# A change to a kernel

A Trainium2 kernel in raw Bass. Each change is traced through the code before it is run; then its result is given, and at the end why.

## The inputs

The reference program's inputs, by name, type and shape:

~~~text
x: float32 [4, 256, 128]
ctx_1024: float32 [4, 256, 128]
fside_1xSxS2_0: float32 [1, 256, 256]
fside_SxS2_0: float32 [256, 256]
mask_Bx1xSxS2_ik1: int32 [4, 1, 256, 256]
mask_BxS2_bk0: bool [4, 256]
g_xattn: float32 [4]
g_ffn: float32 [4]
L0_xattn_adj: float32 [256, 256]
L0_xattn_Wq: float32 [128, 128]
L0_xattn_bq: float32 [128]
L0_xattn_Wk: float32 [128, 128]
L0_xattn_bk: float32 [128]
L0_xattn_Wv: float32 [128, 128]
L0_xattn_bv: float32 [128]
L0_xattn_Wo: float32 [128, 128]
L0_xattn_bo: float32 [128]
L0_ffn_weight: float32 [128, 128]
L0_ffn_bias: float32 [128]
L1_xattn_in_proj_w: float32 [384, 128]
L1_xattn_in_proj_b: float32 [384]
L1_xattn_out_proj_w: float32 [128, 128]
L1_xattn_out_proj_b: float32 [128]
L1_ffn_w_r1: float32 [128, 32]
L1_ffn_b_r1: float32 [32]
L1_ffn_w_r2: float32 [32, 8]
L1_ffn_b_r2: float32 [8]
L1_ffn_w_h1: float32 [128, 32]
L1_ffn_b_h1: float32 [32]
L1_ffn_w_h2: float32 [32, 1]
L1_ffn_b_h2: float32 [1]
L1_ffn_expert_w1: float32 [8, 256, 64]
L1_ffn_expert_b1: float32 [8, 64]
L1_ffn_expert_w2: float32 [8, 64, 384]
L1_ffn_expert_b2: float32 [8, 384]
L1_ffn_w_s1: float32 [256, 64]
L1_ffn_b_s1: float32 [64]
L1_ffn_w_s2: float32 [64, 384]
L1_ffn_b_s2: float32 [384]
L1_ffn_shared_weight: float32 []
L1_ffn_w_f1: float32 [128, 256]
L1_ffn_b_f1: float32 [256]
L1_ffn_w_f2: float32 [256, 128]
L1_ffn_b_f2: float32 [128]
L1_ffn_integration_weight: float32 [128]
L1_ffn_mu: float32 [128]
L2_xattn_Wq: float32 [128, 128]
L2_xattn_bq: float32 [128]
L2_xattn_Wk: float32 [128, 128]
L2_xattn_bk: float32 [128]
L2_xattn_Wv: float32 [128, 128]
L2_xattn_bv: float32 [128]
L2_xattn_Wo: float32 [128, 128]
L2_xattn_bo: float32 [128]
L2_ffn_w_gate: int32 [384, 128]
L2_ffn_w_up: int32 [384, 128]
L2_ffn_w_down: int32 [128, 384]
L3_xattn_Wq: float32 [128, 512]
L3_xattn_Wkv: float32 [128, 1024]
L3_xattn_Wout: float32 [512, 128]
L3_xattn_gm: float32 [128]
L3_xattn_bm: float32 [128]
L3_xattn_gl: float32 [128]
L3_xattn_bl: float32 [128]
L3_ffn_w_gate: float32 [128, 8]
L3_ffn_c_fc: float32 [8, 128, 384]
L3_ffn_c_proj: float32 [8, 192, 128]
~~~

## The kernel

This version passes the check below. Parts that the changes do not touch are left out, as marked.

~~~python
from contextlib import ExitStack
import concourse.bass as bass
from concourse import mybir
P = 128
B, S, D = 4, 256, 128
TOK = B * S
NT = TOK // P
TPB = S // P
NC = TOK // 512
H16, DH = 16, 8
PAD = 32
HG = P // PAD
NG = H16 // HG
PW = NG * P
VW = H16 * DH + PAD - DH
NE = 8
HID1 = 64
HID2 = 384
FF3 = 384
FA = FF3 // 2
F2 = FA - P
H8, DH8 = 8, 64
IN3 = H8 * DH8
CAP = 512
EPS = 1e-5
BIG = 3.0e38
CLAMP = 20.0
DT = 0.1
FU = 2 * (NE + 1) * TOK // 512
LG = 16
UNITS = 64
# ... lines 32 to 36 left out
ALU = mybir.AluOpType
ACT = mybir.ActivationFunctionType
AX = mybir.AxisListType
def columns():
    at, table = 0, {}
    def put(name, width):
        nonlocal at
        table[name] = (at, width)
        at += width
# ... lines 46 to 78 left out
COL, NCOL = columns()
EDGES = [0, COL["wk1"][0], COL["wr1"][0], COL["wq3"][0], COL["wg"][0], NCOL]
# ... lines 81 to 87 left out
LAG, PV_T, OTR_T, SEL_T, OUT_T = 3, 8, 9, 13, 27
PT_SLOTS = 7
PIECES = [(0, S), (S, 2 * S), (2 * S, 4 * S)]
QK_AT = [2, 9, 12]
def program(nc, x_in, ctx_in, ctxT_in, w_in, adj_in, mask_in, pad_in, wint_in, out):
    with ExitStack() as stack:
        def sb(name, shape, dt=F32):
            return stack.enter_context(nc.sbuf_tensor(name, shape, dt))
        def sem(name):
            return stack.enter_context(nc.semaphore(name))
        bank = [stack.enter_context(nc.psum_tensor(f"bank{i}", [P, 512], F32)) for i in range(8)]
        W = sb("W", [P, NCOL])
        X = sb("X", [P, NT, D])
        XN = sb("XN", [P, NT, D])
        XT = sb("XT", [P, TOK])
        CT = sb("CT", [P, TOK])
        ADJ = sb("ADJ", [P, 3, TPB, S])
        PADW = sb("PADW", [P, B * S // 4], I32)
        PADM = PADW[:, :].bitcast(U8).rearrange("p (b k) -> p b k", b=B)
        ADJM = sb("ADJM", [P, B, TPB, S])
        WINT = sb("WINT", [P, 3, HID2], I32)
        ARENA = sb("ARENA", [P, 20480])
        RING = sb("RING", [P, 14, 512])
        small = sb("small", [P, 848])
        NMX = sb("NMX", [P, 2 * UNITS])
        SUMS = sb("SUMS", [P, 2 * UNITS])
        def w(name, a=0, b=None, rows=P, row0=0):
            at, width = COL[name]
            return W[row0:row0 + rows, at + a:at + (width if b is None else b)]
        def col(name, i=0, rows=P):
            at = COL["cols"][0] + CI[name][0] + i
            return W[0:rows, at:at + 1]
        ident = w("ident")
        ones_row = w("ones", rows=1)
        MASK = ARENA[:, 12288:14336].bitcast(I32).rearrange("p (b q k) -> p b q k", b=B, q=TPB)
        ROWS = w("expert_row").bitcast(BF16)
        GATE = small[:, 0:8]
        BQS = small[:, 8:11]
        NANQ, NANB = small[:, 20:28], small[:, 28:32]
        STAT = small[:, 32:80].rearrange("p (t s) -> p t s", t=NT)
        MV = small[:, 80:96].rearrange("p (t s) -> p t s", t=NT)
        RSTD = small[:, 96:104]
        VE = small[:, 104:112]
        HALF = small[:, 112:120]
        AMAX = small[:, 120:122]
        AMAXR = small[:, 122:124]
        SCL = small[:, 124:126]
        UNS = small[:, 128:129]
        SWC = small[:, 130:131]
        SWI = small[:, 131:132]
        LOG = small[:, 140:204].rearrange("p (t e) -> p t e", t=NT)
        EXPL = small[:, 204:268].rearrange("p (t e) -> p t e", t=NT)
        SEL = small[:, 268:332].rearrange("p (t e) -> p t e", t=NT)
        SELB = small[:, 332:396].rearrange("p (t e) -> p t e", t=NT)
        WT8 = small[:, 396:460].rearrange("p (t e) -> p t e", t=NT)
        DEN = small[:, 468:476]
        RDEN = small[:, 476:484]
        RDEN3 = RDEN.rearrange("p (t o) -> p t o", o=1)
        NML = small[:, 484:492].rearrange("p (t o) -> p t o", o=1)
        IDXF = small[:, 492:508].rearrange("p (t k) -> p t k", t=NT)
        IWH = small[:, 536:537]
        BH2H = small[:, 535:536]
        QS = ARENA[:, 0:8192].bitcast(BF16).rearrange("p (h t) -> p h t", h=H16)
        KS = ARENA[:, 8192:12288].bitcast(BF16).rearrange("p (j t) -> p j t", j=H16 // 2)
        V = ARENA[:, 14336:14336 + NT * VW].rearrange("p (t f) -> p t f", t=NT)
        KF, QF = ARENA[:, 15616:16640], ARENA[:, 16640:17664]
        KP = ARENA[:, 17664:19200].bitcast(BF16).rearrange("p (w t) -> p w t", w=3)
        KFS = [KF, ARENA[:, 19200:20224], ARENA[:, 12288:13312]]
        QP = RING[:, 0:3, :].rearrange("p a b -> p (a b)").bitcast(BF16).rearrange("p (w t) -> p w t", w=3)
        BOR = small[0:1, 720:848]
# ... lines 158 to 160 left out
        OTR = XT[:, 0:2 * S].rearrange("p (s q) -> p s q", s=2)
        OTN = XN[:, :, :].rearrange("p t d -> p (t d)").rearrange("p (g q) -> p g q", g=4)
        CX = RING[:, 8:10, :].rearrange("p a (t d) -> p (a t) d", d=D)
        XQ = ARENA[:, 17664:18176].bitcast(BF16)
        W8Q = ARENA[:, 18176:18240].bitcast(BF16)
        HIDR = ARENA[:, 0:5120].rearrange("p (e t) -> p e t", e=5)
        WE2P = ARENA[:, 5120:5120 + (NE + 1) * 3 * D].rearrange("p (e f) -> p e f", e=NE + 1)
        NERR = ARENA[:, 8576:9600]
        VEL = ARENA[:, 9600:10624]
        GACC = ARENA[:, 10624:11648]
        BACC = ARENA[:, 11648:12672]
        INT1 = ARENA[:, 12672:13696]
        SLOTS = [RING[:, i, :] for i in range(12)] + [ARENA[:, 13696 + 512 * i:14208 + 512 * i] for i in range(13)]
        RH = ARENA[:, 0:1024]
        WROW = RING[:, 12, :].bitcast(BF16)
        WBF = small[:, 540:572].bitcast(BF16).rearrange("p (t e) -> p t e", t=NT)
        BE2H = small[:, 508:535]
        XNF = XN[:, :, :].rearrange("p t d -> p (t d)")
        SG = ARENA[:, 0:3072].rearrange("p (h t) -> p h t", h=3)
        HU = ARENA[:, 3072:6144].rearrange("p (h t) -> p h t", h=3)
        WINF = ARENA[:, 6144:6144 + 3 * HID2].rearrange("p (k h) -> p k h", k=3)
        ACC = ARENA[:, 0:1024].rearrange("p (t d) -> p t d", t=NT)
        HE = ARENA[:, 1024:1024 + 2 * 1536].rearrange("p (s t) -> p s t", s=2)
        def SP_OF(u):
            return SLOTS[u % 9]
        def GT_OF(u):
            return SLOTS[9 + u % 8]
        def AT_OF(u):
            return SLOTS[17 + u % 8]
        def SBANK(n):
            return bank[(0, 1, 7)[n % 3]]
        def TBANK(n):
            return bank[(2, 3, 5)[n % 3]]
        def S_OF(n):
            return RING[:, n % 3, :].rearrange("p (q k) -> p q k", q=2)
        def P_OF(n):
            return RING[:, 3 + n % 4, :]
        def PT_OF(n):
            return RING[:, 7 + n % PT_SLOTS, :]
        def LP_OF(u):
            return RING[:, u % 6, :]
        LPT = RING[:, 6:14, :].rearrange("p a b -> p (a b)").rearrange("p (r h k q) -> p r h k q", r=2, h=2, k=4)
        def LPT_OF(G, h2):
            return LPT[:, G % 2, h2, :, :]
        def LBC_OF(G):
            return XT[:, G % 2 * S:G % 2 * S + S]
# ... lines 207 to 214 left out
        s_out = sem("s_out")
# ... lines 216 to 222 left out
        s_fa, s_ea = sem("s_fa"), sem("s_ea")
        s_fb, s_eb = sem("s_fb"), sem("s_eb")
        s_fd, s_ed = sem("s_fd"), sem("s_ed")
# ... lines 226 to 240 left out
        s_x = sem("s_x")
# ... lines 242 to 246 left out
        s_sel = sem("s_sel")
# ... lines 248 to 257 left out
        s_int = sem("s_int")
        s_win = sem("s_win")
        s_fw = sem("s_fw")
        l_s, l_max, l_exp = sem("l_s"), sem("l_max"), sem("l_exp")
        l_t, l_te, l_to = sem("l_t"), sem("l_te"), sem("l_to")
        l_rs, l_pv, l_bc, l_on = sem("l_rs"), sem("l_pv"), sem("l_bc"), sem("l_on")
        l_o, l_x = sem("l_o"), sem("l_x")
        scratch = [nc.dram_tensor(f"scratch{i}", (H16 * 6 * DH, TOK), BF16, kind="Internal").ap() for i in range(6)]
        block = stack.enter_context(nc.Block())
        class Ring:
            def __init__(self, banks, full, empty, full0=0, empty0=0):
                self.banks, self.full, self.empty, self.n = banks, full, empty, 0
                self.full0, self.empty0 = full0, empty0
            def fill(self, eng):
                k = len(self.banks)
                if self.n >= k:
                    eng.wait_ge(self.empty, self.empty0 + self.n - k + 1)
                self.n += 1
                return bank[self.banks[(self.n - 1) % k]]
            def take(self, eng):
                self.n += 1
                eng.wait_ge(self.full, self.full0 + self.n)
                return bank[self.banks[(self.n - 1) % len(self.banks)]]
        def rings():
            return (Ring((6, 7), s_fa, s_ea), Ring((4, 5), s_fb, s_eb),
                    Ring((2, 3), s_fk, s_ek), Ring((0, 1), s_fd, s_ed))
        class WeightRing(Ring):
            def fill(self, eng):
                if self.n >= 2:
                    k = self.n - 2
                    eng.wait_ge(self.empty, k // NE * (NE + 1) + k % NE + 1)
                self.n += 1
                return bank[self.banks[(self.n - 1) % 2]]
        def weight_ring():
            return WeightRing((4, 5), s_fw, s_t1)
        def loop_rings(ra, rb):
            return Ring((6,), s_fa, s_ea, ra.n, ra.n), Ring((4,), s_fb, s_eb, rb.n, rb.n)
        def half(c):
            return slice(c * 512, (c + 1) * 512)
        @block.sync
        def _(sp):
            sp.dma_start(X[:, :, :], x_in).then_inc(s_ldx, 16)
            sp.dma_start(W[:, 0:EDGES[1]], w_in[:, 0:EDGES[1]]).then_inc(s_ld[0], 16)
            sp.dma_start(CT[:, :], ctxT_in).then_inc(s_ldc, 16)
            sp.dma_start(ADJ[:, :, :, :], adj_in).then_inc(s_ldm, 16)
            sp.dma_start(MASK, mask_in).then_inc(s_ldm, 16)
            sp.dma_start(PADW[:, :], pad_in).then_inc(s_ldm, 16)
            sp.dma_start(W[:, EDGES[1]:EDGES[2]], w_in[:, EDGES[1]:EDGES[2]]).then_inc(s_ld[1], 16)
            def write(side, parts, slots, cut, ready, n_ready, written):
                rows = scratch[side].rearrange("(h i d) t -> i h d t", h=H16, i=6)
                for part in range(3):
                    sp.wait_ge(ready, n_ready + part + 1)
                    for i in slots[part]:
                        sp.dma_start(rows[i][:, :, cut], parts[:, part, cut]).then_inc(written, 16)
            def read(side, dst, cut, written, n_written, done):
                sp.wait_ge(written, n_written)
                rows = scratch[side].rearrange("(j e r) t -> e r j t", e=2, r=6 * DH)
                for e in range(2):
                    sp.dma_start(dst(e)[:, :, cut], rows[e][:, :, cut]).then_inc(done, 16)
            def write_keys(a):
                write(a, KP, ((0, 1, 2), (3, 4), (5,)), slice(0, TOK), s_kp, 3 * a, s_kw)
            def read_keys(a):
                read(a, lambda e: KS[64 * e:64 * e + 48, :, :], slice(0, TOK), s_kw, 96 * (a + 1), s_ks)
            def queries(a):
                for k in range(len(PIECES) + 1):
                    if k < len(PIECES):
                        write(3 + a, QP, ((0, 3, 5), (1, 4), (2,)), slice(*PIECES[k]), s_qp,
                              3 * (len(PIECES) * a + k), s_qw[k])
                    if k >= 1:
                        read(3 + a, lambda e: QS[64 * e:64 * e + 48, e::2, :], slice(*PIECES[k - 1]), s_qw[k - 1],
                             96 * (a + 1), s_qs[k - 1])
            write_keys(0)
            sp.wait_ge(s_zero, 1)
            read_keys(0)
            queries(0)
            for i in range(2, 5):
                sp.dma_start(W[:, EDGES[i]:EDGES[i + 1]], w_in[:, EDGES[i]:EDGES[i + 1]]).then_inc(s_ld[i], 16)
            sp.dma_start(WINT[:, :, :], wint_in).then_inc(s_ldw, 16)
            write_keys(1)
            write_keys(2)
            sp.wait_ge(s_s, UNITS)
            read_keys(1)
            queries(1)
            sp.wait_ge(s_zero, 2)
            read_keys(2)
            queries(2)
            sp.wait_ge(s_var, 9)
            sp.dma_start(CX, ctx_in).then_inc(s_ldcx, 16)
            for t in range(NT):
                sp.wait_ge(s_x, t + 1)
                sp.dma_start(out[:, t, :], X[:, t, :]).then_inc(s_out, 16)
            sp.wait_ge(s_out, 16 * NT)
        @block.gpsimd
        def _(pool):
            n_link, n_ln = [0], [0]
            def link(ins):
                n_link[0] += 1
                ins.then_inc(s_pool, 1)
                pool.wait_ge(s_pool, n_link[0])
            def root(a=0, b=NT):
                n_ln[0] += 1
                pool.wait_ge(s_var, n_ln[0])
                nc.gpsimd.tensor_tensor(RSTD[:, a:b], VE[:, a:b], HALF[:, a:b], ALU.pow).then_inc(s_rstd, 1)
            def roots():
                root(0, TPB)
                root(TPB, NT)
            def masks(a):
                if a > 0:
                    pool.wait_ge(s_max, 2 * UNITS * a)
                for b in range(B):
                    for q in range(TPB):
# ... lines 369 to 377 left out
                        nc.gpsimd.tensor_tensor(ADJM[:, b, q, :], ADJM[:, b, q, :], ADJ[:, a, q, :],
                                                ALU.add).then_inc(s_adjm, 1)
            def clear_queries():
                link(nc.gpsimd.memset(ARENA[:, 0:8192], 0.0))
            def clear_rest():
                link(nc.gpsimd.memset(ARENA[:, 8192:12288], 0.0))
                nc.gpsimd.memset(ARENA[:, 14336:14336 + NT * VW], 0.0).then_inc(s_zero, 1)
            def key_parts(a, step):
                K = KFS[a]
# ... lines 387 to 395 left out
                if step == 3:
                    pool.wait_ge(s_kp, 3 * a + 2)
                    nc.gpsimd.tensor_tensor(KP[:, 2, :], K, KP[:, 1, :], ALU.subtract).then_inc(s_kp, 1)
            clear_queries()
            clear_rest()
            pool.wait_ge(s_kp, 1)
            nc.gpsimd.tensor_tensor(KF, KF, KP[:, 0, :], ALU.subtract).then_inc(s_kr, 1)
            pool.wait_ge(s_kp, 2)
            nc.gpsimd.tensor_tensor(KP[:, 2, :], KF, KP[:, 1, :], ALU.subtract).then_inc(s_kp, 1)
            pool.wait_ge(s_set, 1)
            roots()
# ... lines 407 to 450 left out
        def _(act):
            ra, rb, rk, rd = rings()
            def empty_xt(cuts=[(0, 512), (512, 1024)]):
                for a, b in cuts:
                    nc.scalar.activation(XT[:, a:b], ra.take(act)[:, 0:b - a], ACT.Copy).then_inc(s_ea, 1)
            def keys(a):
                for c in range(NC):
                    nc.scalar.activation(KFS[a][:, half(c)], rk.take(act)[:, :], ACT.Identity,
                                         bias=col(f"bk{a}")).then_inc(s_ek, 1)
            def latents():
                for G in range(LG + 2):
# ... lines 462 to 469 left out
                    if G >= 2:
                        H = G - 2
# ... lines 472 to 475 left out
                    if 1 <= G < LG + 1:
                        E = G - 1
# ... lines 478 to 485 left out
            def attention(a):
# ... lines 487 to 540 left out
                for t in range(UNITS + OTR_T):
# ... lines 542 to 558 left out
                    if t >= OTR_T and (t - OTR_T) % 4 == 0 and (t - OTR_T) // 4 < UNITS // 4:
                        g = (t - OTR_T) // 4
                        G = base // 4 + g
# ... lines 562 to 581 left out
            for c in range(NC):
                nc.scalar.activation(WROW[:, half(c)], ra.take(act)[:, :], ACT.Copy).then_inc(s_ea, 1)
            r3 = Ring((6, 7, 3), s_fa, s_ea, ra.n, ra.n)
            def hidden(c, pairs):
                for j in pairs:
                    rows = P if j < 4 else HID1
                    nc.scalar.activation(HIDR[0:rows, j, half(c)], r3.take(act)[0:rows, :], ACT.Gelu,
                                         bias=col("be1", j, rows=rows)).then_inc(s_ea, 1)
            def refine(c):
                for j, (name, i, rows) in enumerate((("bh1", 0, 32), ("bf1", 0, P), ("bf1", 1, P))):
                    nc.scalar.activation(HIDR[0:rows, j, half(c)], r3.take(act)[0:rows, :], ACT.Gelu,
                                         bias=col(name, i, rows=rows)).then_inc(s_ea, 1)
            def halting(c):
                nc.scalar.activation(HIDR[:, 3, half(c)], r3.take(act)[:, :], ACT.Tanh, bias=BH2H,
                                     scale=0.5).then_inc(s_ea, 1)
                nc.scalar.activation(HIDR[:, 4, half(c)], r3.take(act)[:, :], ACT.Identity,
                                     bias=col("bf2")).then_inc(s_ea, 1)
            def exponentials(i):
                for u in range(3 * i, 3 * i + 3):
                    act.wait_ge(s_mn, u + 1)
                    nc.scalar.activation(SP_OF(u), SP_OF(u), ACT.Exp).then_inc(s_ex, 1)
# ... lines 603 to 635 left out
            for h in range(3):
                for c in range(NC):
                    nc.scalar.activation(SG[:, h, half(c)], ra.take(act)[:, :], ACT.Silu).then_inc(s_ea, 1)
            attention(3)
            empty_xt()
            act.wait_ge(s_log, 2)
            nc.scalar.activation(EXPL, EXPL, ACT.Exp).then_inc(s_el, 1)
            for k in range(3 * NE):
                src = ra.take(act)
                if k >= 2:
                    act.wait_ge(s_ed, HU_AT + k - 1)
                nc.scalar.activation(RING[:, k % 2, :], src[:, :], ACT.Silu).then_inc(s_ea, 1)
        @block.tensor
        def _(pe):
            ra, rb, rk, rd = rings()
            n_xn = [0]
            def product(ring, terms, sem_full, cols=None):
                bk = ring.fill(pe)
                for i, (lhsT, rhs) in enumerate(terms):
                    m = lhsT.shape[-1]
                    mm = nc.tensor.matmul(bk[0:m, 0:rhs.shape[-1]], lhsT, rhs, start=(i == 0),
                                          stop=(i == len(terms) - 1))
                mm.then_inc(sem_full, 1)
            def turn(src, t0=0, t1=NT):
                for t in range(t0, t1):
                    if (t - t0) % 4 == 0:
                        bk = ra.fill(pe)
                    pe.wait_ge(s_xn, NT * n_xn[0] + t + 1)
                    i = (t - t0) % 4
                    mm = nc.tensor.transpose(bk[:, i * P:(i + 1) * P], src[:, t, :], ident)
                    if i == 3 or t == t1 - 1:
                        mm.then_inc(s_fa, 1)
                if t1 == NT:
                    n_xn[0] += 1
            def keys(a):
                for c in range(NC):
                    product(rk, [(w(f"wk{a}"), CT[:, half(c)])], s_fk)
            def latents():
                for G in range(LG + 2):
                    if G < LG:
                        b, g = G // 4, G % 4
                        for j in range(4):
# ... lines 678 to 680 left out
                            nc.tensor.matmul(bank[j][:, :], QT3[r:r + 64, g, q:q + P], KT3[r:r + 64, g, b, :],
                                             start=True, stop=True).then_inc(l_s, 1)
                    if G >= 2:
                        H = G - 2
# ... lines 685 to 703 left out
                    if 1 <= G < LG + 1:
                        E = G - 1
# ... lines 706 to 724 left out
            def attention(a):
# ... lines 726 to 771 left out
                for t in range(UNITS + SEL_T):
# ... lines 773 to 804 left out
                    if k >= 0 and k % 4 <= 1 and k // 4 < UNITS // 4:
                        G, part = k // 4, k % 4
                        GG = base // 4 + G
# ... lines 808 to 821 left out
                    if t >= SEL_T and (t - SEL_T) % 4 == 0 and (t - SEL_T) // 4 < UNITS // 4:
                        G = (t - SEL_T) // 4
# ... lines 824 to 879 left out
            def hidden(p, j):
                it, c = divmod(p, NC)
                if it == 1 and j == 0:
                    pe.wait_ge(s_int, c + 1)
                a, b = j * P, min((j + 1) * P, (NE + 1) * HID1)
                terms = [(w("we1x", a, b), (INT1 if it else XT)[:, half(c)])]
                if it == 1:
                    terms.append((w("we1v", a, b), VEL[:, half(c)]))
                product(r3, terms, s_fa)
            def control(u, part):
                p, e = divmod(u, NE + 1)
                return WE2P[:, e, part * D:(part + 1) * D], HIDR[:, e // 2, half(p % NC)]
            def betas(i):
                for u in range(3 * i, 3 * i + 3):
                    if u >= 3:
                        pe.wait_ge(s_bm, u - 2)
                    nc.tensor.matmul(bank[u % 3][:, :], *control(u, 1), start=True, stop=True).then_inc(s_fs, 1)
            def weight(u):
                e = u % (NE + 1)
                if e < NE:
                    product(rw, [(ROWS[:, e * P:(e + 1) * P], WROW[:, half(u // (NE + 1) % NC)])], s_fw)
            def refine(p, j):
                if j == 0:
                    pe.wait_ge(s_xnext, p + 1)
                lhsT = w("wh1") if j == 0 else w("wf1", (j - 1) * P, j * P)
                product(r3, [(lhsT, GACC[:, half(p % NC)])], s_fa)
            def sigma(u, part):
                product(r3, [control(u, part)], s_fa)
            def refined(p, n):
                c = p % NC
                pe.wait_ge(s_ea, n)
                product(r3, [(w("wh2", rows=32), HIDR[0:32, 0, half(c)])], s_fa)
                product(r3, [(w("wf2", f * P, (f + 1) * P), HIDR[:, 1 + f, half(c)]) for f in range(2)], s_fa)
# ... lines 913 to 956 left out
            for t in range(NT):
                if t == 4:
                    pe.wait_ge(s_int, 4)
                bk = rb.fill(pe)
                nc.tensor.transpose(bk[:, 0:P], INT1[:, t * P:(t + 1) * P], ident).then_inc(s_fb, 1)
            pe.wait_ge(s_ld[3], 16)
            attention(2)
# ... lines 964 to 966 left out
            for h in range(3):
                for c in range(NC):
                    product(ra, [(WINF[:, 0, h * P:(h + 1) * P], XT[:, half(c)])], s_fa)
                    product(rd, [(WINF[:, 1, h * P:(h + 1) * P], XT[:, half(c)])], s_fd)
            pe.wait_ge(s_ed, rd.n)
            for t in range(NT):
                product(rb, [(HU[:, h, t * P:(t + 1) * P], WINF[:, 2, h * P:(h + 1) * P]) for h in range(3)], s_fb)
# ... lines 974 to 978 left out
            for t in range(NT):
                mm = nc.tensor.matmul(bk[:, t * NE:(t + 1) * NE], XT[:, t * P:(t + 1) * P], w("wg"),
                                      start=True, stop=True)
            mm.then_inc(s_fb, 1)
            for e in range(NE + 1):
                if e < NE:
                    f = e * FF3
                    for c in range(NC):
                        product(ra, [(w("wfc", f, f + P), XT[:, half(c)])], s_fa)
                        product(rd, [(w("wfc", f + P, f + 2 * P), XT[:, half(c)])], s_fd)
                    f += 2 * P
                    for ring, full in ((ra, s_fa), (rd, s_fd)):
                        bk = ring.fill(pe)
                        for c in range(NC):
                            mm = nc.tensor.matmul(bk[F2 * c:F2 * c + F2, :], w("wfc", f, f + F2), XT[:, half(c)],
                                                  start=True, stop=True)
                        mm.then_inc(full, 1)
                        f += F2
                if e == 1:
                    pe.wait_ge(s_sel, 2)
                    bk = rb.fill(pe)
                    chosen = SEL.rearrange("p t e -> p (t e)")
                    nc.tensor.matmul(bk[:, 0:NT * NE], w("before"), chosen, start=True, stop=False)
                    for d in range(1, NT):
                        mm = nc.tensor.matmul(bk[:, d * NE:NT * NE], w("ones"), chosen[:, 0:(NT - d) * NE],
                                              start=False, stop=(d == NT - 1))
                    mm.then_inc(s_fb, 1)
                if e >= 1:
                    p = e - 1
                    pe.wait_ge(s_ed, rd.n - (3 if e < NE else 0))
                    for t in range(NT):
                        c, r = t // 4, F2 * (t // 4)
                        f = TOK + (t % 4) * P
                        product(rb, [(HE[:, p % 2, t * P:(t + 1) * P], w("wpj", 2 * p * D, (2 * p + 1) * D)),
                                     (HE[r:r + F2, p % 2, f:f + P],
                                      w("wpj", (2 * p + 1) * D, (2 * p + 2) * D, rows=F2, row0=r))], s_fb)
        @block.vector
        def _(dve):
            ra, rb, rk, rd = rings()
            n_link, n_ln, n_xn = [0], [0], [0]
            def chain(ins):
                n_link[0] += 1
                ins.then_inc(s_dve, 1)
            def settle():
                dve.wait_ge(s_dve, n_link[0])
            def link(ins):
                chain(ins)
                settle()
            def layernorm(src, dst, last=True, cuts=((0, NT),)):
                for a, b in cuts:
                    for t in range(a, b):
# ... lines 1030 to 1033 left out
                    settle()
                    nc.vector.tensor_scalar(VE[:, a:b], MV[:, a:b, 1], EPS, None, ALU.add).then_inc(s_var, 1)
                for a, b in cuts:
                    n_ln[0] += 1
# ... lines 1038 to 1046 left out
                settle()
            def residual(block_no, t, src, done=s_eb):
                nc.vector.scalar_tensor_tensor(X[:, t, :], src, GATE[:, block_no:block_no + 1], X[:, t, :],
                                               ALU.mult, ALU.add).then_inc(done, 1)
            def written():
                dve.wait_ge(s_eb, rb.n)
            def mask_terms():
                dve.wait_ge(s_ldm, 48)
                link(nc.vector.tensor_scalar(ADJM[:, :, :, :], MASK, 0, -BIG, ALU.is_equal, ALU.mult))
                chain(nc.vector.tensor_reduce(NANQ, ADJM[:, :, :, :].rearrange("p b q k -> p (b q) k"), AX.X, ALU.max))
                chain(nc.vector.tensor_reduce(NANB, PADM[:, :, :], AX.X, ALU.min))
                settle()
                chain(nc.vector.tensor_scalar(NANQ, NANQ, 1e9, 0.0, ALU.mult, ALU.mult))
                link(nc.vector.tensor_scalar(NANB, NANB, BIG, 1e9, ALU.mult, ALU.mult))
                nc.vector.tensor_scalar(NANB, NANB, 0.0, None, ALU.mult).then_inc(s_set, 1)
            def latents():
                for G in range(LG + 2):
                    if G < LG:
                        for j in range(4):
                            u = 4 * G + j
                            dve.wait_ge(l_s, u + 1)
                            nc.vector.tensor_reduce(NMX[:, u:u + 1], bank[j][:, :], AX.X, ALU.max,
                                                    negate=True).then_inc(l_max, 1)
                    E, H = G - 1, G - 2
                    for j in (0, 2):
# ... lines 1072 to 1095 left out
            def attention(a):
# ... lines 1097 to 1122 left out
                for t in range(UNITS + SEL_T):
# ... lines 1124 to 1142 left out
                    if t >= 6 and (t - 6) % 4 == 0 and (t - 6) // 4 < UNITS // 4:
                        G = (t - 6) // 4
                        dve.wait_ge(s_exp, 2 * (base + 4 * G + 4))
                        nc.vector.reciprocal(SUMS[:, 8 * G:8 * G + 8], SUMS[:, 8 * G:8 * G + 8]).then_inc(s_rs, 1)
                    if t >= SEL_T and (t - SEL_T) % 4 == 0 and (t - SEL_T) // 4 < UNITS // 4:
                        G = (t - SEL_T) // 4
                        GG = base // 4 + G
# ... lines 1150 to 1162 left out
            def logits():
                src = rb.take(dve)
                nc.vector.tensor_copy(LOG.rearrange("p t e -> p (t e)"), src[:, 0:NT * NE]).then_inc(s_eb, 1)
                dve.wait_ge(s_eb, rb.n)
                link(nc.vector.tensor_reduce(NML[:, :, 0], LOG, AX.X, ALU.max, negate=True))
                nc.vector.tensor_tensor(EXPL, LOG, NML.to_broadcast([P, NT, NE]), ALU.add).then_inc(s_log, 1)
            def top2():
                for t in range(NT):
                    chain(nc.vector.max(MAX8[:, t, :], LOG[:, t, :]))
                settle()
                for t in range(NT):
                    chain(nc.vector.max_index(IDX8[:, t, :], MAX8[:, t, :], LOG[:, t, :]))
                settle()
                link(nc.vector.tensor_copy(IDXF, IDX8[:, :, 0:2]))
                iota = w("iota").rearrange("p (o e) -> p o e", o=1).to_broadcast([P, NT, NE])
                for k, sel in enumerate((SEL, SELB)):
                    chain(nc.vector.tensor_tensor(sel, iota, IDXF[:, :, k:k + 1].to_broadcast([P, NT, NE]),
                                                  ALU.is_equal))
                settle()
                nc.vector.tensor_tensor(SEL, SEL, SELB, ALU.add).then_inc(s_sel, 1)
# ... lines 1183 to 1203 left out
            def grid(dst, src, n, scale, t1, t2):
                link(nc.vector.tensor_scalar(t1, src, scale, None, ALU.mult))
                link(nc.vector.tensor_scalar(t2.bitcast(U32), t1.bitcast(U32), 0x7F800000, None, ALU.bitwise_and))
                link(nc.vector.tensor_scalar(t2, t2, 2.0 ** -6, 1.5 * 2.0 ** 20, ALU.max, ALU.mult))
                link(nc.vector.tensor_tensor(t1, t1, t2, ALU.add))
                nc.vector.tensor_tensor(dst, t1, t2, ALU.subtract).then_inc(s_q8, 1)
# ... lines 1210 to 1247 left out
            def minus_error(p, cur):
                c = p % NC
                nc.vector.tensor_scalar(NERR[:, half(c)], cur[:, half(c)], -1.0, col("mu"), ALU.mult,
                                        ALU.add).then_inc(s_nerr, 1)
            def clamped(i):
                for u in range(3 * i, 3 * i + 3):
                    dve.wait_ge(s_fs, u + 1)
                    if u >= 9:
                        dve.wait_ge(s_a1, u - 8)
                    nc.vector.tensor_scalar(SP_OF(u), bank[u % 3][:, :], be2[:, u % (NE + 1), 1:2], CLAMP,
                                            ALU.add, ALU.min).then_inc(s_mn, 1)
            def softplus(i):
                for u in range(3 * i, 3 * i + 3):
                    dve.wait_ge(s_lin, u + 1)
                    nc.vector.scalar_tensor_tensor(SP_OF(u), bank[u % 3][:, :], be2[:, u % (NE + 1), 1:2], SP_OF(u),
                                                   ALU.add, ALU.max).then_inc(s_bm, 1)
# ... lines 1264 to 1284 left out
            def x_next(p):
# ... lines 1286 to 1298 left out
                nc.vector.scalar_tensor_tensor(GACC[:, h], GACC[:, h], DT / 2, cur[:, h],
                                               ALU.mult, ALU.add).then_inc(s_xnext, 1)
            def integrate(p):
                it, c = divmod(p, NC)
                h = half(c)
                cur = INT1 if it else XT
                dve.wait_ge(s_xnext, p + 1)
                dve.wait_ge(s_ea, HALT_AT[p])
                link(nc.vector.scalar_tensor_tensor(NERR[:, h], HIDR[:, 3, h], 1.0, HIDR[:, 4, h],
                                                    ALU.add, ALU.mult))
                nc.vector.scalar_tensor_tensor(INT1[:, h], NERR[:, h], IWH, cur[:, h], ALU.mult,
                                               ALU.add).then_inc(s_int, 1)
                dve.wait_ge(s_int, p + 1)
            rw = weight_ring()
# ... lines 1313 to 1338 left out
            for h in range(3):
                for c in range(NC):
                    k = h * NC + c
                    src = rd.take(dve)
                    dve.wait_ge(s_ea, SILU_AT[0] + k + 1)
                    nc.vector.tensor_tensor(HU[:, h, half(c)], src[:, :], SG[:, h, half(c)],
                                            ALU.mult).then_inc(s_ed, 1)
            for t in range(NT):
                residual(5, t, rb.take(dve)[:, 0:D])
# ... lines 1348 to 1351 left out
            def weights():
                dve.wait_ge(s_el, 3)
                link(nc.vector.tensor_reduce(DEN, EXPL, AX.X, ALU.add))
                link(nc.vector.reciprocal(RDEN, DEN))
                dve.wait_ge(s_sel, 2)
                link(nc.vector.tensor_tensor(WT8, EXPL, SEL, ALU.mult))
                link(nc.vector.tensor_tensor(WT8, WT8, RDEN3.to_broadcast([P, NT, NE]), ALU.mult))
                places = rb.take(dve)[:, 0:NT * NE].rearrange("p (t e) -> p t e", t=NT)
                nc.vector.scalar_tensor_tensor(WT8, places, float(CAP), WT8, ALU.is_lt, ALU.mult).then_inc(s_eb, 1)
            for e in range(NE + 1):
                if e < NE:
                    for i in range(3):
                        k = 3 * e + i
                        src = rd.take(dve)
                        dve.wait_ge(s_ea, SILU_AT[1] + k + 1)
                        if e >= 2:
                            dve.wait_ge(s_fb, rb.n)
                        nc.vector.tensor_tensor(HE[:, e % 2, i * 512:(i + 1) * 512], src[:, :], RING[:, k % 2, :],
                                                ALU.mult).then_inc(s_ed, 1)
                if e == 0:
                    top2()
                if e == 1:
                    weights()
                if e >= 1:
                    p = e - 1
                    dve.wait_ge(s_eb, rb.n)
                    for t in range(NT):
                        src = rb.take(dve)[:, 0:D]
                        if p == 0:
                            nc.vector.tensor_scalar(ACC[:, t, :], src, WT8[:, t, p:p + 1], None,
                                                    ALU.mult).then_inc(s_eb, 1)
                        else:
                            nc.vector.scalar_tensor_tensor(ACC[:, t, :], src, WT8[:, t, p:p + 1], ACC[:, t, :],
                                                           ALU.mult, ALU.add).then_inc(s_eb, 1)
            dve.wait_ge(s_eb, rb.n)
            for t in range(NT):
                nc.vector.scalar_tensor_tensor(X[:, t, :], ACC[:, t, :], GATE[:, 7:8], X[:, t, :],
                                               ALU.mult, ALU.add).then_inc(s_x, 1)
def counts():
    group, proj = UNITS // 4, 2 + 1 + len(PIECES)
    att = proj + group
    pv = [proj]
    xt0 = att + 2
    pv.append(xt0 + proj)
    att1 = xt0 + att
    xt1 = att1 + 2
    n = xt1 + 2 + 2
    sig, halt = {}, []
    n += 3
    for i in range(FU // 3):
        p, g = divmod(i, 3)
        n += 2 + (3 if p >= 1 else 0) if g == 1 else 0
        n += 3 if g == 2 and p + 1 < 2 * NC else 0
        for u in range(3 * i, 3 * i + 3):
            n += 1 if p < NC else 2
            sig[u] = n
        if g == 1 and p >= 1:
            n += 2
            halt.append(n)
    n += 5
    halt.append(n)
    pv.append(n + proj)
    n += att + 2
    silu = [n]
    n += 6 + (2 + 8 + 8) * 2 + 8
    n += 2
    silu.append(n)
    return pv, [xt0, None, xt1], sig, halt, silu
PV_AT, XT_AT, SIG_AT, HALT_AT, SILU_AT = counts()
_att = UNITS // 4 + B
RB_AT = [0, _att + NT, 2 * _att + NT + 1 + NT, 3 * _att + NT + 1 + NT + NT]
OUT_AT = [[RB_AT[a] + g + 1 + len([b for b in range(B) if OUT_T + 16 * b < SEL_T + 4 * g]) for g in range(16)]
          for a in range(3)]
HU_AT = 3 * NC
def pack(inputs):
    import numpy as np
    packed = np.zeros((P, NCOL), np.float32)
    def put(name, a, at=0, row0=0):
        a = np.asarray(a)
        packed[row0:row0 + a.shape[0], COL[name][0] + at:COL[name][0] + at + a.shape[1]] = a
    def put_col(name, a, i=0, row0=0):
        a = np.asarray(a).reshape(-1, 1)
        put("cols", a, CI[name][0] + i, row0)
# ... lines 1435 to 1438 left out
    chosen = np.arange(3 * NE)[:, None] % NE == np.arange(NE * P)[None, :] // P
# ... lines 1440 to 1452 left out
    def spread(a):
        a = a.reshape(H16, DH, -1)
        out = np.zeros((H16, PAD, a.shape[2]), np.float32)
        out[:, 0:DH] = a
        return out.reshape(H16 * PAD, -1)
    for a, (wq, bq, wk, bk, wv, bv, wo, bo) in enumerate(att):
# ... lines 1459 to 1511 left out
def kernel(**inputs):
# ... lines 1513 to 1516 left out
    def tiles(a):
        return np.ascontiguousarray(a.reshape(-1, P, a.shape[-1]).transpose(1, 0, 2))
# ... lines 1519 to 1535 left out
    args = [nc.dram_tensor(f"in_{n}", a.shape, mybir.dt.from_np(a.dtype), kind="ExternalInput").ap()
            for n, a in arrays.items()]
    out = nc.dram_tensor("out_x", (P, NT, D), F32, kind="ExternalOutput").ap()
# ... lines 1539 to 1543 left out
~~~

## The check

Each version is built for the chip and then run in the instruction-level simulator with its race detector on. The run must end, and the outputs must be finite and agree with the reference within bounds. A version can fail by a data race, a semaphore race, a deadlock, NaN or inf, wrong values, a read of memory that it has not written, or a refusal by the build. The simulator fills memory that was never written with NaN and refuses most reads of bytes that still belong to an earlier tile.

## Change 1, to the kernel above

~~~diff
--- before.py
+++ after.py
@@ -179,8 +179,11 @@
         SG = ARENA[:, 0:3072].rearrange("p (h t) -> p h t", h=3)
         HU = ARENA[:, 3072:6144].rearrange("p (h t) -> p h t", h=3)
         WINF = ARENA[:, 6144:6144 + 3 * HID2].rearrange("p (k h) -> p k h", k=3)
-        ACC = ARENA[:, 0:1024].rearrange("p (t d) -> p t d", t=NT)
-        HE = ARENA[:, 1024:1024 + 2 * 1536].rearrange("p (s t) -> p s t", s=2)
+        HG3 = ARENA[:, 0:3 * 1536].rearrange("p (s t) -> p s t", s=3)
+        HW3 = ARENA[:, 4608:4608 + 3 * 1536].rearrange("p (s t) -> p s t", s=3)
+        WROW3 = ARENA[:, 9216:9728].bitcast(BF16)
+        WPART = ARENA[:, 9728:9728 + NT * 3 * NE].rearrange("p (t e) -> p t e", t=NT)
+        OUTT = ARENA[:, 10240:11264]
         def SP_OF(u):
             return SLOTS[u % 9]
         def GT_OF(u):
@@ -258,6 +261,12 @@
         s_int = sem("s_int")
         s_win = sem("s_win")
         s_fw = sem("s_fw")
+        s_wp = sem("s_wp")
+        s_hw = sem("s_hw")
+        s_pj = sem("s_pj")
+        s_acc = sem("s_acc")
+        s_ot = [sem(f"s_ot{c}") for c in range(NC)]
+        s_back = sem("s_back")
         l_s, l_max, l_exp = sem("l_s"), sem("l_max"), sem("l_exp")
         l_t, l_te, l_to = sem("l_t"), sem("l_te"), sem("l_to")
         l_rs, l_pv, l_bc, l_on = sem("l_rs"), sem("l_pv"), sem("l_bc"), sem("l_on")
@@ -343,10 +352,10 @@
             queries(2)
             sp.wait_ge(s_var, 9)
             sp.dma_start(CX, ctx_in).then_inc(s_ldcx, 16)
-            for t in range(NT):
-                sp.wait_ge(s_x, t + 1)
-                sp.dma_start(out[:, t, :], X[:, t, :]).then_inc(s_out, 16)
-            sp.wait_ge(s_out, 16 * NT)
+            for c in range(NC):
+                sp.wait_ge(s_x, c + 1)
+                sp.dma_start(out[:, 4 * c:4 * c + 4, :], X[:, 4 * c:4 * c + 4, :]).then_inc(s_out, 16)
+            sp.wait_ge(s_out, 16 * NC)
         @block.gpsimd
         def _(pool):
             n_link, n_ln = [0], [0]
@@ -641,10 +650,17 @@
             act.wait_ge(s_log, 2)
             nc.scalar.activation(EXPL, EXPL, ACT.Exp).then_inc(s_el, 1)
             for k in range(3 * NE):
+                if k == 3 * 3:
+                    for c in range(NC):
+                        act.wait_ge(s_fb, ROWS_AT + c + 1)
+                        nc.scalar.activation(WROW3[0:3 * NE, half(c)], bank[(4, 5)[(ROWS_AT + c) % 2]][0:3 * NE, :],
+                                             ACT.Copy).then_inc(s_eb, 1)
                 src = ra.take(act)
-                if k >= 2:
-                    act.wait_ge(s_ed, HU_AT + k - 1)
-                nc.scalar.activation(RING[:, k % 2, :], src[:, :], ACT.Silu).then_inc(s_ea, 1)
+                if k >= 4:
+                    act.wait_ge(s_ed, HU_AT + k - 3)
+                nc.scalar.activation(RING[:, k % 4, :], src[:, :], ACT.Silu).then_inc(s_ea, 1)
+            act.wait_ge(s_acc, 1)
+            nc.scalar.activation(OUTT[:, half(0)], bank[2][:, :], ACT.Copy).then_inc(s_ot[0], 1)
         @block.tensor
         def _(pe):
             ra, rb, rk, rd = rings()
@@ -980,38 +996,74 @@
                 mm = nc.tensor.matmul(bk[:, t * NE:(t + 1) * NE], XT[:, t * P:(t + 1) * P], w("wg"),
                                       start=True, stop=True)
             mm.then_inc(s_fb, 1)
-            for e in range(NE + 1):
-                if e < NE:
-                    f = e * FF3
+            def up(e):
+                f = e * FF3
+                for c in range(NC):
+                    product(ra, [(w("wfc", f, f + P), XT[:, half(c)])], s_fa)
+                    product(rd, [(w("wfc", f + P, f + 2 * P), XT[:, half(c)])], s_fd)
+                f += 2 * P
+                for ring, full in ((ra, s_fa), (rd, s_fd)):
+                    bk = ring.fill(pe)
                     for c in range(NC):
-                        product(ra, [(w("wfc", f, f + P), XT[:, half(c)])], s_fa)
-                        product(rd, [(w("wfc", f + P, f + 2 * P), XT[:, half(c)])], s_fd)
-                    f += 2 * P
-                    for ring, full in ((ra, s_fa), (rd, s_fd)):
-                        bk = ring.fill(pe)
-                        for c in range(NC):
-                            mm = nc.tensor.matmul(bk[F2 * c:F2 * c + F2, :], w("wfc", f, f + F2), XT[:, half(c)],
-                                                  start=True, stop=True)
-                        mm.then_inc(full, 1)
-                        f += F2
+                        mm = nc.tensor.matmul(bk[F2 * c:F2 * c + F2, :], w("wfc", f, f + F2), XT[:, half(c)],
+                                              start=True, stop=True)
+                    mm.then_inc(full, 1)
+                    f += F2
+            def places():
+                pe.wait_ge(s_sel, 2)
+                bk = rb.fill(pe)
+                chosen = SEL.rearrange("p t e -> p (t e)")
+                nc.tensor.matmul(bk[:, 0:NT * NE], w("before"), chosen, start=True, stop=False)
+                for d in range(1, NT):
+                    mm = nc.tensor.matmul(bk[:, d * NE:NT * NE], w("ones"), chosen[:, 0:(NT - d) * NE],
+                                          start=False, stop=(d == NT - 1))
+                mm.then_inc(s_fb, 1)
+            def weight_rows():
+                pe.wait_ge(s_wp, 1)
+                for c in range(NC):
+                    bk = rb.fill(pe)
+                    for i in range(4):
+                        mm = nc.tensor.matmul(bk[0:3 * NE, i * P:(i + 1) * P], WPART[:, 4 * c + i, :], ident,
+                                              start=True, stop=True)
+                    mm.then_inc(s_fb, 1)
+                pe.wait_ge(s_eb, rb.n)
+            weighted_at = {}
+            def spread_weight(e):
+                weighted_at[e] = rb.n + NC
+                for c in range(NC):
+                    product(rb, [(ROWS[0:3 * NE, e * P:(e + 1) * P], WROW3[0:3 * NE, half(c)])], s_fb)
+            def down(e):
+                pe.wait_ge(s_hw, NC * (e + 1))
+                pe.wait_ge(s_eb, weighted_at[e])
+                for c in range(NC):
+                    nc.tensor.matmul(bank[2 + c][:, :], w("wpj", 2 * e * D, (2 * e + 1) * D),
+                                     HW3[:, e % 3, half(c)], start=(e == 0), stop=False)
+                for c in range(NC):
+                    mm = nc.tensor.matmul(bank[2 + c][:, :],
+                                          w("wpj", (2 * e + 1) * D, (2 * e + 2) * D, rows=F2, row0=F2 * c),
+                                          HW3[F2 * c:F2 * c + F2, e % 3, TOK:TOK + 512], start=False,
+                                          stop=(e == NE - 1))
+                    if c == 0 and e == NE - 1:
+                        mm.then_inc(s_acc, 1)
+                mm.then_inc(s_acc if e == NE - 1 else s_pj, 1)
+            for e in range(NE):
+                up(e)
                 if e == 1:
-                    pe.wait_ge(s_sel, 2)
-                    bk = rb.fill(pe)
-                    chosen = SEL.rearrange("p t e -> p (t e)")
-                    nc.tensor.matmul(bk[:, 0:NT * NE], w("before"), chosen, start=True, stop=False)
-                    for d in range(1, NT):
-                        mm = nc.tensor.matmul(bk[:, d * NE:NT * NE], w("ones"), chosen[:, 0:(NT - d) * NE],
-                                              start=False, stop=(d == NT - 1))
-                    mm.then_inc(s_fb, 1)
-                if e >= 1:
-                    p = e - 1
-                    pe.wait_ge(s_ed, rd.n - (3 if e < NE else 0))
-                    for t in range(NT):
-                        c, r = t // 4, F2 * (t // 4)
-                        f = TOK + (t % 4) * P
-                        product(rb, [(HE[:, p % 2, t * P:(t + 1) * P], w("wpj", 2 * p * D, (2 * p + 1) * D)),
-                                     (HE[r:r + F2, p % 2, f:f + P],
-                                      w("wpj", (2 * p + 1) * D, (2 * p + 2) * D, rows=F2, row0=r))], s_fb)
+                    places()
+                if e == 2:
+                    weight_rows()
+                for k in SPREAD_AT[e]:
+                    spread_weight(k)
+                for k in DOWN_AT[e]:
+                    down(k)
+            down(NE - 1)
+            pe.wait_ge(s_ed, rd.n)
+            for c in range(NC):
+                pe.wait_ge(s_ot[c], 1)
+                for i in range(4):
+                    mm = nc.tensor.transpose(bank[c][:, i * P:(i + 1) * P], OUTT[:, (4 * c + i) * P:(4 * c + i + 1) * P],
+                                             ident)
+                mm.then_inc(s_back, 1)
         @block.vector
         def _(dve):
             ra, rb, rk, rd = rings()
@@ -1358,35 +1410,53 @@
                 link(nc.vector.tensor_tensor(WT8, WT8, RDEN3.to_broadcast([P, NT, NE]), ALU.mult))
                 places = rb.take(dve)[:, 0:NT * NE].rearrange("p (t e) -> p t e", t=NT)
                 nc.vector.scalar_tensor_tensor(WT8, places, float(CAP), WT8, ALU.is_lt, ALU.mult).then_inc(s_eb, 1)
-            for e in range(NE + 1):
-                if e < NE:
-                    for i in range(3):
-                        k = 3 * e + i
-                        src = rd.take(dve)
-                        dve.wait_ge(s_ea, SILU_AT[1] + k + 1)
-                        if e >= 2:
-                            dve.wait_ge(s_fb, rb.n)
-                        nc.vector.tensor_tensor(HE[:, e % 2, i * 512:(i + 1) * 512], src[:, :], RING[:, k % 2, :],
-                                                ALU.mult).then_inc(s_ed, 1)
+                dve.wait_ge(s_eb, rb.n)
+                for i in range(3):
+                    link(nc.vector.tensor_copy(WBF, WT8))
+                    part = nc.vector.tensor_copy(WPART[:, :, NE * i:NE * (i + 1)], WBF)
+                    if i < 2:
+                        link(part)
+                        link(nc.vector.tensor_tensor(WT8, WT8, WPART[:, :, NE * i:NE * (i + 1)], ALU.subtract))
+                part.then_inc(s_wp, 1)
+                rb.n += NC
+            done_at = {}
+            def gated(e):
+                if e >= 3:
+                    dve.wait_ge(s_hw, NC * (e - 2))
+                    dve.wait_ge(s_eb, done_at[e - 3])
+                for i in range(3):
+                    k = 3 * e + i
+                    src = rd.take(dve)
+                    dve.wait_ge(s_ea, SILU_AT[1] + k + 1)
+                    nc.vector.tensor_tensor(HG3[:, e % 3, i * 512:(i + 1) * 512], src[:, :], RING[:, k % 4, :],
+                                            ALU.mult).then_inc(s_ed, 1)
+            def weighted(e):
+                if e >= 3:
+                    dve.wait_ge(s_pj, e - 2)
+                for c in range(NC):
+                    wgt = rb.take(dve)
+                    r = slice(F2 * c, F2 * c + F2)
+                    dve.wait_ge(s_ed, HU_AT + 3 * e + 3)
+                    nc.vector.tensor_tensor(HW3[:, e % 3, half(c)], HG3[:, e % 3, half(c)], wgt[:, :],
+                                            ALU.mult).then_inc(s_hw, 1)
+                    nc.vector.tensor_tensor(HW3[r, e % 3, TOK:TOK + 512], HG3[r, e % 3, TOK:TOK + 512],
+                                            wgt[r, :], ALU.mult).then_inc(s_eb, 1)
+                done_at[e] = rb.n
+            for e in range(NE):
+                gated(e)
                 if e == 0:
                     top2()
                 if e == 1:
                     weights()
-                if e >= 1:
-                    p = e - 1
-                    dve.wait_ge(s_eb, rb.n)
-                    for t in range(NT):
-                        src = rb.take(dve)[:, 0:D]
-                        if p == 0:
-                            nc.vector.tensor_scalar(ACC[:, t, :], src, WT8[:, t, p:p + 1], None,
-                                                    ALU.mult).then_inc(s_eb, 1)
-                        else:
-                            nc.vector.scalar_tensor_tensor(ACC[:, t, :], src, WT8[:, t, p:p + 1], ACC[:, t, :],
-                                                           ALU.mult, ALU.add).then_inc(s_eb, 1)
-            dve.wait_ge(s_eb, rb.n)
-            for t in range(NT):
-                nc.vector.scalar_tensor_tensor(X[:, t, :], ACC[:, t, :], GATE[:, 7:8], X[:, t, :],
-                                               ALU.mult, ALU.add).then_inc(s_x, 1)
+                for k in SPREAD_AT[e]:
+                    weighted(k)
+            dve.wait_ge(s_acc, 2)
+            nc.vector.tensor_copy(OUTT[:, half(1)], bank[3][:, :]).then_inc(s_ot[1], 1)
+            for c in range(NC):
+                dve.wait_ge(s_back, c + 1)
+                nc.vector.scalar_tensor_tensor(X[:, 4 * c:4 * c + 4, :],
+                                               bank[c][:, :].rearrange("p (t d) -> p t d", t=4), GATE[:, 7:8],
+                                               X[:, 4 * c:4 * c + 4, :], ALU.mult, ALU.add).then_inc(s_x, 1)
 def counts():
     group, proj = UNITS // 4, 2 + 1 + len(PIECES)
     att = proj + group
@@ -1423,6 +1493,9 @@
 OUT_AT = [[RB_AT[a] + g + 1 + len([b for b in range(B) if OUT_T + 16 * b < SEL_T + 4 * g]) for g in range(16)]
           for a in range(3)]
 HU_AT = 3 * NC
+ROWS_AT = RB_AT[3] + 2
+SPREAD_AT = [[], [], [0], [1], [2], [3, 4], [5, 6], [7]]
+DOWN_AT = [[], [], [], [0], [1], [2], [3, 4], [5, 6]]
 def pack(inputs):
     import numpy as np
     packed = np.zeros((P, NCOL), np.float32)
~~~

### Trace

1. The hunks, in order.
   - Views: ACC and HE go. HG3 is ARENA 0:4608, HW3 4608:9216, WROW3 9216:9728 (1024 bf16), WPART 9728:9920, OUTT 10240:11264.
   - Semaphores added: s_wp, s_hw, s_pj, s_acc, s_ot[0..1], s_back.
   - Sync: two output DMAs of four tiles each, instead of eight.
   - Scalar: two weight-row copies before k=9, incrementing s_eb; the RING rotation goes from 2 to 4 slots; a final copy of bank 2.
   - Tensor: up, places, weight_rows, spread_weight, down (accumulating in banks 2 and 3), then transposes back into banks 0 and 1.
   - Vector: a three-part split of WT8, gated, weighted, and the final residual per half.
   - Tables: ROWS_AT, SPREAD_AT, DOWN_AT.

2. Are the new ARENA regions free? SG, HU and WINF lie in 0:7296. HU and WINF are read by the `product(rb, ...)` calls, whose results `residual(5, ...)` takes before this phase. The operands of the part between (lines 158-160, latents) are left out. Its results feed X and so LOG, and vector, scalar and tensor all work downstream of that. No printed line shows a late reader. WROW3 rows 0:24 and all 24 WPART columns are written before their reads.

3. RING slots 2 and 3 are newly written at k=2 and 3 with no s_ed wait. Could an older reader remain? Scalar has passed `act.wait_ge(s_log, 2)`, which follows the logits and so everything that consumed LP_OF in RING. For reuse, k=4 waits HU_AT+1, the increment of gated k=0; k=23 waits HU_AT+20, that of k=19. Both equal slot reader k-4, so the count is exact.

4. The rb numbering. `RB_AT[3]` is 60+8+1+8+8 = 85. Logits makes 86 and places 87, so ROWS_AT = 87. The row fills have n=87 (bank 5) and n=88 (bank 4); scalar waits s_fb 88 and 89 and picks `(4, 5)[87 % 2]` = 5, then 4. They agree if the third-attention code adds no rb fills; those lines are partly left out and do not contradict it. Printed residual has a `done` argument and separate l_x exists.

5. Does s_eb, now incremented by two engines, admit a wrong increment? Vector's 87 (WT8) is awaited by `dve.wait_ge(s_eb, rb.n)` before s_wp. Tensor fills rows only after s_wp, so scalar's 88 and 89 come later. `pe.wait_ge(s_eb, rb.n)` waits 89 before any spread; vector's 90 needs the spread fill s_fb 90. Vector advances by `rb.n += NC`, to 89. The increments are strictly ordered.

6. The weight split. i=0: WBF copied and linked, part linked, WT8 reduced and linked; i=1 the same; i=2 ends with part incrementing s_wp alone. Every read-after-write crosses a wait. Weight_rows multiplies WPART [128,24] by ident, giving [24,128] four times into 512 columns. ROWS holds `arange(3*NE) % NE == column // P`, so the spread sums the parts e, e+8, e+16 on all 128 partitions. The three bf16 parts keep nearly full fp32 precision.

7. Is there a deadlock early? up(1) needs gated(0) and some of gated(1). Places needs s_sel from top2, done at e=0. Weights needs places, issued before up(2). up(2)'s last rd fill, k=8, needs gated k=6, which follows weights. Scalar's row copies precede k=9; weight_rows needs only k≤8 consumed by then. Spread(0) follows, and weighted(0) takes s_fb 90 and 91. No cycle.

8. Middle trips. Tensor e=5: up(5), spread(3), spread(4), down(2). Spread(4) fills need weighted(3), which needs s_pj≥1 from down(0) at e=3. Weighted(4) needs s_pj≥2, down(1) at e=4. Tensor e=6: spread(5), spread(6), down(3), down(4). Spread(6) needs weighted(5), s_pj≥3, down(2) at e=5. Weighted(6) needs s_pj≥4, down(3), queued after spread(6), which does not wait on weighted(6). At e=7, spread(7) needs weighted(6); weighted(7) needs s_pj≥5, down(4). Every chain reaches an already issued producer.

9. HG3 and HW3 rotation. gated(5) needs weighted(2), done at e=4, and gated(7) needs weighted(4), done at e=5, so `done_at` is always filled. Weighted(e) waits s_pj e-2, meaning down(e-3) has read that slot. down(0) waits s_hw 2 and s_eb weighted_at[0] = 89+2 = 91, which are weighted(0)'s increments. The weighted reads wait `HU_AT + 3 * e + 3`, covering all three gated writes.

10. A suspicion: both weighted operations read `wgt`, but only the second increments s_eb, and spread(4) may refill the bank on s_eb 96 alone. Can the first still be reading? The Trainium skill's VectorE page says the next operation does not start until the pipe empties, and its TensorE page calls the vector queue strict FIFO. The hazard that page warns of is a later instruction reading stale written data. Here the only question is whether the first operation's reads precede the second's completion, and starting in that order after the flush closes it. Whether the race detector credits it is the remaining doubt.

11. Down's PSUM groups. Bank 2+c gets start at e=0 on the full K=128 matmul; all later ones accumulate, with stop at the last. The second matmuls use rows 0:64 and 64:128, one row tile per bank; the two different row tiles write different banks. The Trainium skill's PSUM page makes `first_mm` clear only its own bank, so fills in 0, 1, 4 to 7 leave these sums intact. Older users of banks 2 and 3 precede the logits. Operands agree: wpj [128,128] stationary, HW3 [128,512] moving.

12. The F2 layout: HG3 columns 1024:1536 hold tokens 0-511 on partitions 0:64 and 512-1023 on 64:128, as up writes them. Weighted uses `wgt[r, :]` of the matching c, and both halves are written before down reads them.

13. The tail. s_acc 1 comes from bank 2's last matmul and s_acc 2 from bank 3's, in tensor order. Scalar writes OUTT half 0, vector half 1; tensor waits s_ot[c] for each. Banks 0 and 1 are free after `pe.wait_ge(s_ed, rd.n)`. Transposes return tokens to partitions, matching X[:, 4c:4c+4, :]. The residual has one PSUM input and one SBUF input, which is legal. s_x 1 and 2 gate the DMAs, and s_out ends at 32.

14. Weighing: no step ends in a certain fault. The riskiest new access is the refill of banks 4 and 5 behind the first weighted read, closed by the in-order second operation's `then_inc(s_eb, 1)`; next is ROWS_AT, whose base rests partly on omitted lines. The forecast is a pass.

Verdict before the run: it passes the check (chance of passing: 74 in 100).

### Result

The version passed the check. It also gave the right result on a Trainium2 chip.

## Why change 1 passed

A near version failed with a semaphore race:

~~~text
SemaphoreRace: PE (I-7367) waits for semaphore $173 s_ot >= 1, which can be met by DVE (I-10546) (incremented it to 1) and also by Activation (I-2570) (incremented it to 2): on hardware the wait may pass after either.
~~~

From that version to this one:

~~~diff
--- before.py
+++ after.py
@@ -266,5 +266,5 @@
         s_pj = sem("s_pj")
         s_acc = sem("s_acc")
-        s_ot = sem("s_ot")
+        s_ot = [sem(f"s_ot{c}") for c in range(NC)]
         s_back = sem("s_back")
         l_s, l_max, l_exp = sem("l_s"), sem("l_max"), sem("l_exp")
@@ -661,5 +661,5 @@
                 nc.scalar.activation(RING[:, k % 4, :], src[:, :], ACT.Silu).then_inc(s_ea, 1)
             act.wait_ge(s_acc, 1)
-            nc.scalar.activation(OUTT[:, half(0)], bank[2][:, :], ACT.Copy).then_inc(s_ot, 1)
+            nc.scalar.activation(OUTT[:, half(0)], bank[2][:, :], ACT.Copy).then_inc(s_ot[0], 1)
         @block.tensor
         def _(pe):
@@ -1060,5 +1060,5 @@
             pe.wait_ge(s_ed, rd.n)
             for c in range(NC):
-                pe.wait_ge(s_ot, c + 1)
+                pe.wait_ge(s_ot[c], 1)
                 for i in range(4):
                     mm = nc.tensor.transpose(bank[c][:, i * P:(i + 1) * P], OUTT[:, (4 * c + i) * P:(4 * c + i + 1) * P],
@@ -1452,5 +1452,5 @@
                     weighted(k)
             dve.wait_ge(s_acc, 2)
-            nc.vector.tensor_copy(OUTT[:, half(1)], bank[3][:, :]).then_inc(s_ot, 1)
+            nc.vector.tensor_copy(OUTT[:, half(1)], bank[3][:, :]).then_inc(s_ot[1], 1)
             for c in range(NC):
                 dve.wait_ge(s_back, c + 1)
~~~

The place where it could most easily break is the tail. Two engines fill OUTT: Activation copies bank 2 into `half(0)` after `act.wait_ge(s_acc, 1)`, and DVE copies bank 3 into `half(1)` after `dve.wait_ge(s_acc, 2)`. No printed line orders the two copies, so either may complete first.

The near version gave both copies `.then_inc(s_ot, 1)` and had PE wait `s_ot >= c + 1`. For c = 0 the wait is `>= 1`. The message shows DVE raising it to 1 and Activation to 2, so PE could transpose `half(0)` before Activation's copy had finished. The second wait, `>= 2`, needs both increments.

In the passing version `pe.wait_ge(s_ot[c], 1)` watches a semaphore of its own: `s_ot[0]` is raised only by Activation and `s_ot[1]` only by DVE. Each wait therefore proves exactly the half that is read next.

The deciding rule is the message's: a wait must not be satisfiable by either of two unordered increments. s_acc shares one semaphore safely, because PE raises it twice in program order, and the Trainium skill says matmuls complete in that order. s_eb also has two incrementing engines here, but waits order its 87th to 90th counts.

The trace in hindsight. The forecast was right. Step 13 decided it: "tensor waits s_ot[c] for each" is the protecting line, though the step never asks what one shared count would allow. Step 10 is false where it says "starting in that order after the flush closes it". The VectorE page adds that a next operation that is not held starts earlier; for c = 0 both operations start at partition 0, so by its model the second is not held. The strict FIFO queue is what remains. The result settles the step's doubt about the detector, and the chip gave the right output. Steps 2 and 4 rested on left-out lines; the pass is consistent with ROWS_AT = 85 + 2 = 87.

To carry over. When a change lets two engines each produce part of what a third engine reads, check that no wait on a shared count can be met by the other engine's unordered increment; a semaphore per producer closes this.
